# A change to a kernel

A Trainium2 kernel in raw Bass. Each change is traced through the code before it is run; then its result is given, and at the end why.

## The inputs

From the reference program:

~~~python
kernel_name = 'mk_metaformer_d4_conv_nhwc256_r2_9624d7'
~~~

The reference program's inputs, by name, type and shape:

~~~text
x: float32 [8, 32, 32, 128]
L0_conv_w1: float32 [128, 16]
L0_conv_b1: float32 [16]
L0_conv_w2: float32 [16, 128]
L0_conv_b2: float32 [128]
L0_conv_gamma: float32 [128]
L0_conv_beta: float32 [128]
L0_conv_moving_mean: float32 [128]
L0_conv_moving_var: float32 [128]
L0_ffn_gate_w: float32 [128, 8]
L0_ffn_gate_b: float32 [8]
L0_ffn_w1: float32 [8, 128, 512]
L0_ffn_b1: float32 [8, 512]
L0_ffn_w2: float32 [8, 512, 128]
L0_ffn_b2: float32 [8, 128]
L1_conv_W1: float32 [128, 32]
L1_conv_b1: float32 [32]
L1_conv_W2: float32 [32, 72]
L1_conv_b2: float32 [72]
L1_ffn_Wg: float32 [128, 8]
L1_ffn_bg: float32 [8]
L1_ffn_W1: float32 [8, 128, 512]
L1_ffn_b1: float32 [8, 512]
L1_ffn_W2: float32 [8, 512, 128]
L1_ffn_b2: float32 [8, 128]
L2_conv_base_weight: float32 [128, 128]
L2_conv_spline_weight: float32 [128, 128, 9]
L2_conv_spline_scaler: float32 [128, 128]
L2_conv_bn_base_gamma: float32 [128]
L2_conv_bn_base_beta: float32 [128]
L2_conv_bn_base_mean: float32 [128]
L2_conv_bn_base_var: float32 [128]
L2_conv_bn_spline_gamma: float32 [128]
L2_conv_bn_spline_beta: float32 [128]
L2_conv_bn_spline_mean: float32 [128]
L2_conv_bn_spline_var: float32 [128]
L2_ffn_gate_w: float32 [128, 8]
L2_ffn_gate_b: float32 [8]
L2_ffn_W1: float32 [8, 128, 256]
L2_ffn_b1: float32 [8, 256]
L2_ffn_W2: float32 [8, 256, 128]
L2_ffn_b2: float32 [8, 128]
L3_conv_W: float32 [128, 128]
L3_ffn_gate_w: float32 [128, 16]
L3_ffn_gate_b: float32 [16]
L3_ffn_w1: float32 [16, 128, 256]
L3_ffn_w2: float32 [16, 128, 256]
L3_ffn_w3: float32 [16, 256, 128]
~~~

## The kernel

This version passes the check below. Parts that the changes do not touch are left out, as marked.

~~~python
from contextlib import ExitStack
import numpy as np
import concourse.bass as bass
from concourse import mybir
ALU = mybir.AluOpType
ACT = mybir.ActivationFunctionType
AX = mybir.AxisListType
F32 = mybir.dt.float32
BF16 = mybir.dt.bfloat16
I32 = mybir.dt.int32
P = 128
C = 128
B, HH, WW = 8, 32, 32
# ... lines 14 to 35 left out
        self.eng, self.sem, self.before, self.n = eng, sem, before, 0
    def note(self, ins):
        self.n += 1
        ins.then_inc(self.sem.h, 1)
    def settle(self):
        self.eng.wait_ge(self.sem.h, self.before + self.n)
    def link(self, ins):
        self.note(ins)
        self.settle()
# ... lines 45 to 76 left out
        self.rows1 = sb("rows_second_choice", [P, NT, ROW])
# ... lines 78 to 174 left out
    ch.link(dve.scalar_tensor_tensor(out=var4, in0=spare, scalar=4.0 / C, in1=var4, op0=ALU.mult, op1=ALU.add))
def norm_mixer(k, layer):
# ... lines 177 to 185 left out
    def when(name, n):
        return s[name].h, s[name].base + n
    with ExitStack() as ctx, nc.Block() as block:
# ... lines 189 to 206 left out
        def _(dve):
# ... lines 208 to 224 left out
            dve.reciprocal(k.rstd[:], k.rstd[:]).then_inc(s["rstd_ready"].h, 1)
# ... lines 226 to 245 left out
        def _(act):
# ... lines 247 to 251 left out
            def normalise(b):
                for t in range(b * TPB + 3, (b + 1) * TPB, 4):
                    ins = act.activation(k.xn[:, t, :], k.x[:, t, :], ACT.Identity, scale=k.rstd[:, t:t + 1],
                                         bias=k.var4[:, t:t + 1])
                ins.then_inc(s["norm_rest"].h, 1)
# ... lines 257 to 264 left out
            normalise(0)
            for b in range(B):
                if b + 1 < B:
                    normalise(b + 1)
# ... lines 269 to 289 left out
class Router:
# ... lines 291 to 354 left out
    def when(self, name, n):
        return self.s[name].h, self.s[name].base + n
# ... lines 357 to 465 left out
    def norm(self, dve, b):
        k, tiles = self.k, slice(b * TPB, (b + 1) * TPB)
        dve.wait_ge(*self.when("route_root", b + 1))
        dve.reciprocal(k.rstd[:, tiles], k.rstd[:, tiles]).then_inc(self.s["route_rstd"].h, 1)
# ... lines 470 to 475 left out
    def invert(self, dve, b):
        k, tiles = self.k, slice(b * TPB, (b + 1) * TPB)
        dve.wait_ge(*self.when("route_root", b + 1))
        dve.reciprocal(k.rstd[:, tiles], k.rstd[:, tiles]).then_inc(self.s["route_rstd"].h, 1)
# ... lines 480 to 515 left out
    def place(self, dve, b):
# ... lines 517 to 537 left out
        ch.link(dve.reciprocal(w0, wsum[:, 0, :]))
# ... lines 539 to 553 left out
        ch.note(dve.scalar_tensor_tensor(out=self.seg_tmp[:, 0, 0:n], in0=here, scalar=mine, in1=self.seg_step[:, 0:n],
                                         op0=ALU.is_le, op1=ALU.mult, accum_out=tile))
        ch.link(dve.scalar_tensor_tensor(out=self.seg_tmp[:, 1, 0:n], in0=here, scalar=mine, in1=jumps,
                                         op0=ALU.is_le, op1=ALU.mult, accum_out=row))
# ... lines 558 to 585 left out
        ch.link(dve.scalar_tensor_tensor(out=start[:, E:n], in0=whole, scalar=float(P), in1=start[:, 0:E], op0=ALU.mult,
                                         op1=ALU.add))
        ch.note(dve.tensor_tensor_scan(self.seg_end[:], self.seg_ones[:], self.seg_len[:], 0.0, ALU.mult, ALU.add))
        ch.link(dve.tensor_tensor(jump[:], start[:, 1:n + 1], start[:, 0:n], ALU.subtract))
        ch.link(dve.scalar_tensor_tensor(out=jump[:], in0=self.seg_len[:], scalar=float(-P), in1=jump[:], op0=ALU.mult,
                                         op1=ALU.add))
# ... lines 592 to 596 left out
    def keep_sum(self, act, b):
        k, tiles = self.k, slice(b * TPB, (b + 1) * TPB)
        act.wait_ge(*self.when("mix_turned", b + 1))
        bank = self.fold_bank(b)
        act.activation(k.x[:, tiles, :].rearrange("p t c -> p (t c)"),
                       k.ps[:, bank:bank + 2, :].rearrange("p a n -> p (a n)"), ACT.Copy).then_inc(self.s["sum_kept"].h, 1)
    def root(self, act, b):
        k, tiles = self.k, slice(b * TPB, (b + 1) * TPB)
        act.wait_ge(*self.when("add_step", (b + 1) * self.stat_ops))
        act.activation(k.rstd[:, tiles], k.var4[:, tiles], ACT.Sqrt, bias=k.eps5,
                       scale=0.25).then_inc(self.s["route_root"].h, 1)
    def normalise(self, act, b):
        k = self.k
        act.wait_ge(*self.when("route_rstd", 2 * b + 2))
        for t in range(b * TPB, (b + 1) * TPB):
            ins = act.activation(k.rows0[:, t, 0:C], k.x[:, t, :], ACT.Identity, scale=k.rstd[:, t:t + 1],
                                 bias=k.var4[:, t:t + 1])
        ins.then_inc(self.s["rows_ready"].h, 1)
    def keep_rows(self, act, b):
        k, tiles = self.k, slice(b * TPB, (b + 1) * TPB)
        act.wait_ge(*self.when("rows_turned", b + 1))
        if b:
            act.wait_ge(*self.when("logits_ready", b))
        act.activation(self.turned[:], k.ps[:, self.BANK_A:self.BANK_B + 1, :].rearrange("p a n -> p (a n)"),
                       ACT.Copy).then_inc(self.s["rows_kept"].h, 1)
        if self.K == 2:
            act.activation(k.rows1[:, tiles, 0:C], k.rows0[:, tiles, 0:C], ACT.Copy).then_inc(self.s["rows_copied"].h, 1)
    def exp(self, act, b):
        act.wait_ge(*self.when("choose_step", (b + 1) * self.choose_ops))
        if b:
            act.wait_ge(*self.when("slots_ready", self.K * b))
        act.activation(self.exo[:], self.ex[:], ACT.Exp).then_inc(self.s["exp_ready"].h, 1)
# ... lines 629 to 655 left out
    def scalar_between(self, act, b, n, after):
        for step, part in zip(after, (self.root, self.keep_rows, self.exp)):
# ... lines 658 to 683 left out
    first = k.wts[:, 0:E * wide].rearrange("p (e f) -> p e f", e=E)
    second = k.wts[:, E * wide:E * wide + E * F].rearrange("p (e j c) -> p e j c", e=E, j=F // P)
    return first, second
RING = 16
TAILS = [
    dict(pe=(0, 4, 5, 7), dve=(0, 2, 6, 8, 9), act=(2, 4, 7), send=8),
    dict(pe=(0, 4, 5, 8), dve=(0, 2, 6, 9, 10), act=(2, 4, 7), send=9),
    dict(pe=(0, 6, 8, 12), dve=(0, 3, 9, 13, 14), act=(3, 6, 10), send=12),
    dict(pe=(0, 6, 8, 12), dve=(0, 3, 9, 13, 14), act=(3, 6, 10), send=12),
]
class Experts:
    PSX, PSH, PSY = 0, 2, 4
    HB = 4
    def __init__(self, k, layer, ctx, route):
        nc, f = k.nc, FFN[layer]
        self.k, self.layer, self.f, self.route, self.tail = k, layer, f, route, TAILS[layer]
        self.E, self.K, self.F = E, K, F = f["E"], f["K"], f["F"]
        self.T = N * K // P + E
        self.J = J = F // P
        self.gated, self.guard = f["gated"], f["guard"]
        self.wide = wide = 2 * F if f["gated"] else F
        self.b1, self.b2 = (None, None) if f["gated"] else (ffn_inputs(k, layer)[3], ffn_inputs(k, layer)[5])
        self.first, self.second = expert_weight_views(k, layer)
        self.vector_copies = not f["gated"] and not f["guard"]
        self.split = (route.first_tiles - 1) // RING
        names = ("x_turned", "x_copied", "w_copied", "hidden_ready", "act_ready", "gated_ready", "y_ready", "y_read", "y_guarded",
                 "guard_step", "bias_columns", "bias_rows", "bias_weighted")
        self.s = {n: k.sem(n) for n in names}
        self.s_row = [k.sem(f"slot_rows{r}") for r in range(RING)]
        self.s_out = [k.sem(f"results_sent{r}") for r in range(RING)]
        self.loads = 16 * len(expert_weight_loads(k, layer))
        self.uses = [len(range(r, self.T, RING)) for r in range(RING)]
        taken = {0: 0, 1: 0}
        def room(rows, a, n):
            at = taken[rows]
            taken[rows] += a * n
            assert taken[rows] <= route.first_images * TPB * ROW
            return k.flat((k.rows0, k.rows1)[rows])[:, at:at + a * n].rearrange("p (a n) -> p a n", n=n)
        self.rt, self.ys = room(1, RING, ROW), room(1, RING, C)
        self.xt, self.wc, self.hs = room(0, 2, C), room(0, 2, wide), room(0, self.HB, F)
        self.gs = room(0, self.HB, F) if f["gated"] else self.hs
        if f["guard"]:
            self.gm = room(0, 6, C)
            self.carry = ctx.enter_context(nc.sbuf_tensor("guard_carry", [P, 2], F32))
        if self.b2 is not None:
            self.b2rows, self.wb = room(0, E, C), room(0, 4, C)
            self.bcol = ctx.enter_context(nc.sbuf_tensor(f"bias_columns_{layer}", [P, E * J], F32))
    def when(self, name, n):
        return self.s[name].h, self.s[name].base + n
    def result_bank(self, u):
        return self.k.ps[:, self.PSY + u % 2, 0:C]
    def expert_of(self, eng, t):
        return eng.value_load(self.k.tile_expert[0:1, bass.ds(t, 1)], min_val=0, max_val=self.E - 1)
    def weights_here(self, eng):
        sem = self.k.sem("weights_loaded")
        eng.wait_ge(sem.h, sem.base + self.loads)
    def tiles(self, eng, step):
        for u in range(RING):
            step(u, u, False)
        with eng.Fori(1, self.split) as g:
            for u in range(RING):
                step(g * RING + u, u, False)
        eng.wait_ge(*self.route.when("table_loaded", 64))
        groups = self.T // RING
        if groups - 1 > self.split:
            with eng.Fori(self.split, groups - 1) as g:
                for u in range(RING):
                    step(g * RING + u, u, False)
        for t in range((groups - 1) * RING, self.T):
            step(t, t % RING, t == self.T - 1)
    def sync_early(self, sp):
        if self.b1 is not None:
            sp.dma_start(self.bcol[:], self.b1.rearrange("e (j h) -> h (e j)", h=P),
                         allow_slow_non_contiguous=True).then_inc(self.s["bias_columns"].h, 16)
    def sync(self, sp):
        k, route = self.k, self.route
        def load(t, u):
            row = sp.value_load(k.tile_row[0:1, bass.ds(t, 1)], min_val=0, max_val=self.E * REGION)
            if past(t, RING):
                sp.wait_ge(self.s_out[u].h, self.s_out[u].base + (t - u) * (16 // RING))
# ... lines 764 to 774 stand in the diff
                for u in range(RING):
                    load(g * RING + u, u)
        sp.wait_ge(*route.when("pads_ready", 1))
        for u in range(RING):
            load(padding * RING + u, u)
            if u % (RING // self.E) == 0:
                route.send_pad(sp, u * self.E // RING)
        if self.split > padding + 1:
            with sp.Fori(padding + 1, self.split) as g:
                for u in range(RING):
                    load(g * RING + u, u)
        route.load_table(sp, 1)
        sp.wait_ge(*route.when("rows_sent", 16 * TPB * self.K * B))
        sp.wait_ge(*route.when("pads_sent", 16 * self.E))
        with sp.Fori(self.split, self.T // RING) as g:
            for u in range(RING):
                load(g * RING + u, u)
        for t in range(self.T // RING * RING, self.T):
            load(t, t % RING)
    def tensor(self, pe):
        k, f, route, s_row = self.k, self.f, self.route, self.s_row
        def turn_rows(t, u):
            pe.wait_ge(s_row[u].h, s_row[u].base + (t - u) * (16 // RING) + 16)
            pe.transpose(k.ps[:, self.PSX + u % 2, 0:P], self.rt[:, u, 0:C], k.ident[:]).then_inc(self.s["x_turned"].h, 1)
        def hidden(t, u):
            pe.wait_ge(*self.when("x_copied", t + 1))
            if not self.vector_copies:
                pe.wait_ge(*self.when("w_copied", t + 1))
            for j in range(self.wide // P):
                ins = pe.matmul(k.ps[:, self.PSH + u % 2, j * P:(j + 1) * P], self.wc[:, u % 2, j * P:(j + 1) * P],
                                self.xt[:, u % 2, :], start=True, stop=True)
            ins.then_inc(self.s["hidden_ready"].h, 1)
        def result(t, u):
            e = self.expert_of(pe, t)
            pe.wait_ge(*self.when("gated_ready" if self.gated else "act_ready", t + 1))
            if past(t, 2):
                pe.wait_ge(*self.when("y_read", t - 1))
            for j in range(self.J):
                ins = pe.matmul(self.result_bank(u), self.gs[:, u % self.HB, j * P:(j + 1) * P],
                                self.second[:, bass.ds(e, 1), j, :].rearrange("p a c -> p (a c)"),
                                start=(j == 0), stop=(j == self.J - 1))
            ins.then_inc(self.s["y_ready"].h, 1)
        back, rows, gate, rank = self.tail["pe"]
        def step(t, u, last):
            at = t if isinstance(t, int) else -1
            if not last:
                turn_rows(t + 1, (u + 1) % RING)
            if at == rows:
                route.turn_rows(pe, B - 1)
            if at == gate:
                route.gate(pe, B - 1)
            if at == rank:
                route.rank(pe, B - 1)
            if at == 2 and route.halves:
                pe.wait_ge(*route.half_added(B - 1, 1))
            if at == 2 and route.folded:
                pe.wait_ge(*route.when("sum_kept", B))
            if past(t, 2):
                result(t - 2, (u - 2) % RING)
            hidden(t, u)
        if not route.folded:
            route.turn_back(pe, B - 1)
        self.weights_here(pe)
        turn_rows(0, 0)
        self.tiles(pe, step)
        result(self.T - 2, (self.T - 2) % RING)
        result(self.T - 1, (self.T - 1) % RING)
    def scalar(self, act):
        k, f, route = self.k, self.f, self.route
        def copy_weights(t, u):
            e = self.expert_of(act, t)
            if past(t, 2):
                act.wait_ge(*self.when("hidden_ready", t - 1))
            act.activation(self.wc[:, u % 2, :], self.first[:, bass.ds(e, 1), :].rearrange("p a f -> p (a f)"),
                           ACT.Copy).then_inc(self.s["w_copied"].h, 1)
        def activate(t, u):
            if not self.gated:
                e = self.expert_of(act, t)
            act.wait_ge(*self.when("hidden_ready", t + 1))
            if self.gated:
# ... lines 855 to 868 left out
        root, keep, exp = self.tail["act"]
        def step(t, u, last):
# ... lines 871 to 873 left out
            if at == root:
                route.root(act, B - 1)
                if route.scalar_norm:
                    route.normalise(act, B - 1)
            if at == keep:
                route.keep_rows(act, B - 1)
            if at == exp:
                route.exp(act, B - 1)
            activate(t, u)
        if route.folded:
            route.keep_sum(act, B - 1)
# ... lines 885 to 894 left out
        k, f, route = self.k, self.f, self.route
# ... lines 896 to 972 left out
        k, route, T = self.k, self.route, self.T
# ... lines 974 to 1004 left out
def mixer_fractal(k):
    nc, i = k.nc, k.ins
    RED = i["L0_conv_w1"].shape[1]
    names = ("mix_loaded", "mix_v", "mix_range", "mix_allmax", "mix_logs", "mix_contrast", "mix_squares", "mix_energy",
             "mix_sq1", "mix_bn", "mix_prep", "mix_zeroed", "mix_mm", "mix_excite", "mix_sig", "mix_root", "mix_excited", "mix_sim", "mix_used", "mix_minus")
    s = {n: k.sem(n) for n in names}
    def when(name, n):
        return s[name].h, s[name].base + n
# ... lines 1013 to 1017 left out
    energy = k.mixed.rearrange("p (b n) -> p b n", b=B)
    with ExitStack() as ctx, nc.Block() as block:
# ... lines 1020 to 1035 left out
        def log_of(b, j):
            if j in (0, 3) or b % 2:
                return logs[:, j, :]
            return (energy if j == 1 else slope)[:, B - 1, :]
# ... lines 1040 to 1052 left out
        exc = sb("excite", [P, B])
# ... lines 1054 to 1066 left out
        def fold_late(pe, b):
            pe.wait_ge(*when("mix_used", b + 1))
            for t in range(TPB):
                ins = pe.matmul(place_of(b, t), energy[:, b, t * P:(t + 1) * P], minus[:], start=False, stop=True,
                                skip_group_check=True)
            return ins
        route = Router(k, 0, ctx, None, None, room=w[:, 8192:10024], scalar_norm=True, folded=fold_late)
# ... lines 1074 to 1079 left out
            sp.dma_start(w2[:], i["L0_conv_w2"]).then_inc(s["mix_loaded"].h, 16)
            sp.dma_start(b1[:], i["L0_conv_b1"].rearrange("(c a) -> c a", a=1)).then_inc(s["mix_loaded"].h, 16)
            sp.wait_ge(*when("mix_loaded", 16 * 8))
            sp.wait_ge(*when("mix_logs", 4 * B))
            ex.sync_early(sp)
            route.load_gate(sp)
            route.load_weights(sp)
            ex.sync(sp)
        BOX = 9
        PRE = 6
        def picture(v):
            return v.rearrange("p (h w) -> p h w", w=WW)
        @block.vector
        def _(dve):
            ch = Chain(dve, s["mix_v"], s["mix_v"].base)
            dve.tensor_scalar(minus[:], k.ident[:], -1.0, None, ALU.mult).then_inc(s["mix_minus"].h, 1)
            ch.note(dve.tensor_reduce(rng[:, 0, :], inner, AX.XY, ALU.max))
            ch.link(dve.tensor_reduce(rng[:, 1, :], inner, AX.XY, ALU.min))
            dve.tensor_scalar(rng[:, 1, :], rng[:, 1, :], -1.0, None, ALU.mult).then_inc(s["mix_range"].h, 1)
            bnc = Chain(dve, s["mix_bn"], s["mix_bn"].base)
            dve.wait_ge(*when("mix_loaded", 16 * 8))
            dve.wait_ge(*when("mix_sq1", 1))
            bnc.link(dve.reciprocal(bn[:, 1:2], bn[:, 0:1]))
            bnc.link(dve.tensor_tensor(bn[:, 1:2], bn[:, 1:2], vec[:, 1:2], ALU.mult))
            bnc.link(dve.tensor_tensor(bn[:, 2:3], bn[:, 1:2], vec[:, 3:4], ALU.mult))
            bnc.note(dve.tensor_tensor(bn[:, 2:3], vec[:, 2:3], bn[:, 2:3], ALU.subtract))
            bnc.note(dve.tensor_scalar(bn[:, 3:4], bn[:, 1:2], slope_scale, None, ALU.mult))
            dve.wait_ge(*when("mix_allmax", 1))
            ch.link(dve.tensor_tensor(inv[:], rngall[:, 0, :], rngall[:, 1, :], ALU.add))
            ch.link(dve.tensor_scalar(inv[:], inv[:], 1e-7, None, ALU.add))
            ch.link(dve.reciprocal(inv[:], inv[:]))
            ch.link(dve.tensor_scalar(lowest[:], rngall[:, 1, :], -1.0, None, ALU.mult))
            assert ch.n == PRE
            def make_slope(b):
                dve.wait_ge(*when("mix_squares", 5 * b + 3))
                dve.scalar_tensor_tensor(out=slope[:, b, :], in0=contrast[0], scalar=3.0, in1=slope[:, b, :], op0=ALU.mult,
                                         op1=ALU.add, accum_out=sums[:, b:b + 1]).then_inc(s["mix_sim"].h, 1)
            def make_energy(b):
                c2 = Chain(dve, s["mix_energy"], s["mix_energy"].base + b * 3)
                dve.wait_ge(*when("mix_squares", 5 * b + 4))
                c2.link(dve.tensor_tensor(sqr[0], sqr[0], sqr[1], ALU.add))
                c2.link(dve.tensor_tensor(sqr[0], sqr[0], sqr[2], ALU.add))
                dve.wait_ge(*when("mix_squares", 5 * (b + 1)))
                c2.link(dve.tensor_tensor(energy[:, b, :], sqr[0], energy[:, b, :], ALU.mult))
            for b in range(B):
                ch = Chain(dve, s["mix_v"], s["mix_v"].base + PRE + b * BOX)
                if b == 0:
                    dve.wait_ge(*when("mix_zeroed", 1))
                ch.link(dve.tensor_scalar(inner[:, b], inner[:, b], lowest[:, b:b + 1], inv[:, b:b + 1],
                                          ALU.subtract, ALU.mult))
                def across(out, src, shift):
                    cols = out.shape[2]
                    ch.link(dve.tensor_tensor(out, src[:, :, 0:cols], src[:, :, shift:shift + cols], ALU.add))
                def down(out, src, shift):
                    rows = out.shape[1]
                    ch.link(dve.tensor_tensor(out, src[:, 0:rows, :], src[:, shift:shift + rows, :], ALU.add))
                across(wide2[:, 1:33, :], ch4[:, b, 1:33, :], 1)
                if b:
                    dve.wait_ge(*when("mix_logs", 4 * b - 1))
                down(s2[:, :, 2:35], wide2, 1)
                across(wide4[:, 2:35, :], s2, 2)
                if b:
                    dve.wait_ge(*when("mix_logs", 4 * b - 3))
                down(s4[:, :, 4:39], wide4, 2)
                if b:
                    make_slope(b - 1)
                across(wide8[:, 4:39, :], s4, 4)
                if b:
                    dve.wait_ge(*when("mix_logs", 4 * b - 2))
                down(s8[:, 0:39, 0:39], wide8, 4)
                if b:
                    dve.wait_ge(*when("mix_contrast", 3 * b))
                across(wide16, s8, 8)
                down(s16, wide16, 8)
                assert ch.n == BOX
                if b:
                    make_energy(b - 1)
            make_slope(B - 1)
            dve.wait_ge(*when("mix_sim", B))
            dve.tensor_scalar(sq[:], sums[:], slope_scale / IMG, None, ALU.mult).then_inc(s["mix_prep"].h, 1)
            c2 = Chain(dve, s["mix_sim"], s["mix_sim"].base + B)
            def invert_norm(b):
                dve.wait_ge(*when("mix_root", 2 * b + 2))
# ... lines 1163 to 1173 stand in the diff
            for b in range(B):
                at = energy[:, b, :]
# ... lines 1176 to 1183 stand in the diff
                if b:
                    route.choose(dve, b - 1)
                if b + 1 < B:
                    difference(b + 1)
                if b:
                    route.place(dve, b - 1)
            ex.vector(dve)
        @block.gpsimd
        def _(pool):
            pool.wait_ge(*when("mix_range", 1))
            pool.partition_all_reduce(rngall[:].rearrange("p a b -> p (a b)"), rng[:].rearrange("p a b -> p (a b)"), P,
                                      bass.bass_isa.ReduceOp.max).then_inc(s["mix_allmax"].h, 1)
            route.send_most(pool)
            ex.gpsimd(pool)
        @block.scalar
        def _(act):
            views = (s2[:, 1:33, 3:35], s4[:, 2:34, 6:38], s8[:, 4:36, 4:36], s16)
            act.wait_ge(*when("mix_loaded", 16 * 8))
            act.activation(bn[:, 0:1], vec[:, 4:5], ACT.Sqrt, bias=k.eps3).then_inc(s["mix_sq1"].h, 1)
            act.activation(w[:, 0:taken], k.zeros[:, 0:1].to_broadcast([P, taken]), ACT.Copy).then_inc(s["mix_zeroed"].h, 1)
            def log(b, j):
                act.wait_ge(*when("mix_v", PRE + b * BOX + 1 + 2 * (j + 1)))
                if b and j == 0:
                    act.wait_ge(*when("mix_contrast", 3 * b))
                act.activation(log_of(b, j).rearrange("p (h w) -> p h w", w=WW), views[j], ACT.Ln,
                               bias=k.eps7).then_inc(s["mix_logs"].h, 1)
            def square(b, j, scale):
                if b and j < 2:
                    act.wait_ge(*when("mix_energy", 3 * b - 2 * j))
                act.wait_ge(*when("mix_contrast", 3 * b + (1, 0, 2).index(j) + 1))
                act.activation(sqr[j], contrast[j], ACT.Square, scale=scale).then_inc(s["mix_squares"].h, 1)
            def square_two(b):
                square(b, 1, 0.5 ** 0.5)
                act.activation(slope[:, b, :], contrast[1], ACT.Copy).then_inc(s["mix_squares"].h, 1)
                square(b, 0, 0.5 ** 0.5)
            def square_slope(b):
                act.wait_ge(*when("mix_sim", b + 1))
                act.activation(energy[:, b, :], slope[:, b, :], ACT.Square, scale=norm_scale).then_inc(s["mix_squares"].h, 1)
            for b in range(B):
                if b:
                    square_two(b - 1)
                log(b, 1)
                log(b, 2)
                if b:
                    square(b - 1, 2, 0.5)
                log(b, 0)
                log(b, 3)
                if b:
                    square_slope(b - 1)
            def roots(b):
                act.wait_ge(*when("mix_energy", 3 * (b + 1)))
                act.activation(energy[:, b, :], energy[:, b, :], ACT.Sqrt).then_inc(s["mix_root"].h, 1)
                act.wait_ge(*when("mix_root", 2 * b + 1))
                act.activation(energy[:, b, :], energy[:, b, :], ACT.Identity, bias=k.eps7).then_inc(s["mix_root"].h, 1)
            def gates(b):
                if b >= 2:
                    act.wait_ge(*when("mix_used", b - 1))
                act.activation(sqr[b % 2], slope[:, b, :], ACT.Sigmoid, scale=bn[:, 3:4],
# ... lines 1242 to 1247 stand in the diff
                               scale=exc[:, b:b + 1]).then_inc(s["mix_excited"].h, 1)
            square_two(B - 1)
# ... lines 1250 to 1277 stand in the diff
            pe.wait_ge(*when("mix_minus", 1))
            plus = k.ident[:]
            terms = {1: ((plus, 2), (minus[:], 1)), 0: ((plus, 3), (minus[:], 0)),
                     2: ((plus, 3), (plus, 0), (minus[:], 2), (minus[:], 1))}
            for b in range(B):
                pe.wait_ge(*when("mix_logs", 4 * b + 2))
                for n, (j, parts) in enumerate(terms.items()):
                    if b:
                        pe.wait_ge(*when("mix_squares", 5 * (b - 1) + 2 + n))
                    if n == 1:
                        pe.wait_ge(*when("mix_logs", 4 * b + 4))
                        if b:
                            pe.wait_ge(*when("mix_sim", b))
                    for half in range(2):
                        for m, (weights, scale) in enumerate(parts):
                            ins = pe.matmul(k.ps[:, 2 * j + half, :], weights,
                                            log_of(b, scale)[:, half * BANK:(half + 1) * BANK],
                                            start=(m == 0), stop=(m == len(parts) - 1))
                    ins.then_inc(s["mix_contrast"].h, 1)
            pe.wait_ge(*when("mix_loaded", 16 * 8))
            pe.wait_ge(*when("mix_prep", 1))
            pe.wait_ge(*when("mix_squares", 5 * (B - 1) + 3))
            pe.matmul(k.ps[0:RED, 0, 0:B], w1[:], sq[:], start=True, stop=True).then_inc(s["mix_mm"].h, 1)
            pe.wait_ge(*when("mix_excite", 1))
            pe.matmul(k.ps[:, 1, 0:B], w2[:], hid[:], start=True, stop=True).then_inc(s["mix_mm"].h, 1)
            pe.wait_ge(*when("mix_squares", 5 * B))
            fold_early(pe, 0)
            for b in range(B):
                route.turn_back(pe, b)
                if b:
                    route.rank(pe, b - 1)
                if b + 1 < B:
                    fold_early(pe, b + 1)
                    route.turn_rows(pe, b)
                    route.gate(pe, b)
            ex.tensor(pe)
    ex.done()
    route.done()
def mixer_involution(k):
    nc, i = k.nc, k.ins
    RED = i["L1_conv_W1"].shape[1]
    TAPS = 9
    GROUPS = i["L1_conv_W2"].shape[1] // TAPS
    GC = C // GROUPS
    PER = 2 * TAPS
    names = ("inv_loaded", "inv_prep", "inv_bias", "inv_ones", "inv_hidden", "inv_part", "inv_rest", "inv_kernel", "inv_product",
             "inv_sum", "inv_stored")
    s = {n: k.sem(n) for n in names}
    loads = 16 * (4 * 2 + 2)
    PREP = 1 + 5 + 8 + 3 + 1
    def when(name, n):
        return s[name].h, s[name].base + n
    ch4 = k.ch[:].rearrange("p (b h w) -> p b h w", b=B, h=34)
    with ExitStack() as ctx, nc.Block() as block:
        def sb(name, shape, dt=F32):
            return ctx.enter_context(nc.sbuf_tensor(name, shape, dt))
        tail = slice(7 * TPB * ROW, 7 * TPB * ROW + 2 * BANK)
        hidden_parts = k.flat(k.rows0)[:, tail].bitcast(BF16).rearrange("p (x a n) -> p x a n", x=2, a=2)
        hid_a, hid_b = hidden_parts[:, 0], hidden_parts[:, 1]
        rest = sb("hidden_rest", [P, BANK])
        prods = [k.flat(k.rows1)[:, tail][:, 0:BANK], k.flat(k.rows1)[:, tail][:, BANK:2 * BANK]]
        used = 2 * FFN[1]["E"] * FFN[1]["F"]
        spans = k.wts[:, used:used + TAPS * C].bitcast(BF16).rearrange("p (x n) -> p x n", x=2)
        span_a, span_b = spans[:, 0], spans[:, 1]
        gather = k.wts[:, used + TAPS * C:used + 2 * TAPS * C].rearrange("p (t c) -> p t c", t=TAPS)
        left = used + 2 * TAPS * C
        mixed_first = k.wts[:, left:left + IMG]
        prods.append(k.wts[:, left + IMG:left + IMG + BANK])
        prods.append(sb("last_product", [P, BANK])[:])
        bias_row = k.flat(k.rows1)[0:1, 0:TAPS * C]
        def mixed(b):
            return mixed_first if b == 0 else k.ch[:, (b - 1) * 34 * 34:(b - 1) * 34 * 34 + IMG]
        route = Router(k, 1, ctx, mixed, lambda b: (s["inv_stored"], s["inv_stored"].base + 2 * (b + 1)))
        ex = Experts(k, 1, ctx, route)
        w1 = sb("reduce_w", [P, RED])
        w1r = sb("reduce_w_four_times", [P, 4, RED])
        w2 = sb("span_w", [P, GROUPS * TAPS])
        w2p = sb("span_w_parts", [P, 5, GROUPS * TAPS], BF16)
        b2row = sb("span_b_row", [1, GROUPS * TAPS])
        b1 = sb("reduce_b", [P, 1])
# ... lines 1358 to 1431 left out
        def _(act):
# ... lines 1433 to 1450 left out
            for b in range(B):
                if b:
                    route.root(act, b - 1)
                bias(b, 1)
                if b:
                    route.keep_rows(act, b - 1)
                store(b, 0)
                if b:
                    route.exp(act, b - 1)
# ... lines 1460 to 1520 left out
def mixer_spline(k):
# ... lines 1522 to 1529 left out
    def when(name, n):
        return s[name].h, s[name].base + n
    with ExitStack() as ctx, nc.Block() as block:
# ... lines 1533 to 1550 left out
        route = Router(k, 2, ctx, lambda b: k.ch[:, b * IMG:(b + 1) * IMG],
                       lambda b: (s["spl_mixed"], s["spl_mixed"].base + b + 1))
# ... lines 1553 to 1572 left out
        def _(dve):
# ... lines 1574 to 1591 left out
            for j in range(2):
                g, bt, mn = (vec[:, 4 * j + a:4 * j + a + 1] for a in range(3))
                ch.link(dve.reciprocal(bn[:, j, 1:2], bn[:, j, 0:1]))
# ... lines 1595 to 1605 left out
            ch.note(dve.reciprocal(rng[:, 2:3], rng[:, 1:2]))
# ... lines 1607 to 1635 left out
        def _(act):
# ... lines 1637 to 1644 left out
            for b in range(B):
                if b:
                    route.root(act, b - 1)
# ... lines 1648 to 1652 left out
                if b:
                    route.keep_rows(act, b - 1)
                    route.exp(act, b - 1)
# ... lines 1656 to 1695 left out
def mixer_attention(k):
# ... lines 1697 to 1700 left out
    def when(name, n):
        return s[name].h, s[name].base + n
# ... lines 1703 to 1706 left out
    with ExitStack() as ctx, nc.Block() as block:
# ... lines 1708 to 1712 left out
        route = Router(k, 3, ctx, None, lambda b, h: when("att_y", b * PER + (h + 1) * KEYS),
                       halves=lambda h: k.ps[:, 4 + h, :])
# ... lines 1715 to 1733 left out
        def _(act):
# ... lines 1735 to 1738 left out
            def root(b):
                v = ssq[:, b * TPB:(b + 1) * TPB]
                act.wait_ge(*when("att_norm", 2 * b + 1))
                act.activation(v, v, ACT.Sqrt).then_inc(s["att_root"].h, 1)
# ... lines 1743 to 1750 left out
            for b in range(B):
                if b + 1 < B:
                    norms(b + 1)
                root(b)
# ... lines 1755 to 1765 left out
        def _(dve):
# ... lines 1767 to 1773 left out
            for b in range(B):
# ... lines 1775 to 1781 left out
                dve.reciprocal(v, v).then_inc(s["att_norm"].h, 1)
# ... lines 1783 to 1900 left out
~~~

## The check

Each version is built for the chip and then run in the instruction-level simulator with its race detector on. The run must end, and the outputs must be finite and agree with the reference within bounds. A version can fail by a data race, a semaphore race, a deadlock, NaN or inf, wrong values, a read of memory that it has not written, or a refusal by the build. The simulator fills memory that was never written with NaN and refuses most reads of bytes that still belong to an earlier tile.

## Change 1, to the kernel above

~~~diff
--- before.py
+++ after.py
@@ -764,11 +764,12 @@
             sp.dma_start(self.rt[:, u, :], k.dispatched[bass.ds(row, P), :]).then_inc(self.s_row[u].h, 16)
         route.load_table(sp, 0)
         sp.wait_ge(*route.when("rows_sent", 16 * TPB * self.K * route.first_images))
-        for u in range(RING):
-            load(u, u)
+        load(0, 0)
         if self.b2 is not None:
             sp.dma_start(self.b2rows.rearrange("p e c -> p (e c)"),
                          self.b2.rearrange("e c -> (e c)").partition_broadcast(P)).then_inc(self.s["bias_rows"].h, 16)
+        for u in range(1, RING):
+            load(u, u)
         padding = min(2, self.split - 1)
         if padding > 1:
             with sp.Fori(1, padding) as g:
@@ -1163,11 +1164,11 @@
                 c2.note(dve.reciprocal(energy[:, b, :], energy[:, b, :]))
             def difference(b):
                 dve.wait_ge(*when("mix_excited", b + 1))
+                dve.wait_ge(*when("mix_sig", 2 * b + 1))
                 if b:
                     dve.wait_ge(*when("mix_used", b))
                 c2.note(dve.tensor_tensor(logs[:, 1, :], logs[:, 2 + b % 2, :], sqr[b % 2], ALU.subtract))
             invert_norm(0)
-            invert_norm(1)
             make_energy(B - 1)
             route.reset(dve)
             difference(0)
@@ -1176,8 +1177,7 @@
                 if b:
                     route.add(dve, b - 1)
                     route.invert(dve, b - 1)
-                    if b + 1 < B:
-                        invert_norm(b + 1)
+                    invert_norm(b)
                 dve.wait_ge(*when("mix_sig", 2 * b + 2))
                 c2.link(dve.tensor_tensor(at, slope[:, b, :], at, ALU.mult))
                 dve.tensor_tensor(at, at, logs[:, 1, :], ALU.mult).then_inc(s["mix_used"].h, 1)
@@ -1242,6 +1242,7 @@
                                bias=bn[:, 2:3]).then_inc(s["mix_sig"].h, 1)
                 act.wait_ge(*when("mix_sig", 2 * b + 1))
                 act.activation(slope[:, b, :], slope[:, b, :], ACT.Square, scale=norm_scale).then_inc(s["mix_sig"].h, 1)
+            def excite(b):
                 if b >= 2:
                     act.wait_ge(*route.when("mix_turned", b - 1))
                 act.activation(picture(logs[:, 2 + b % 2, :]), inner[:, b], ACT.Copy,
@@ -1250,28 +1251,31 @@
             roots(0)
             square(B - 1, 2, 0.5)
             square_slope(B - 1)
-            roots(1)
             act.wait_ge(*when("mix_mm", 1))
             act.activation(hid[:], k.ps[0:RED, 0, 0:B], ACT.Relu, bias=b1[:]).then_inc(s["mix_excite"].h, 1)
             act.wait_ge(*when("mix_bn", 5))
             act.wait_ge(*when("mix_mm", 2))
             act.activation(exc[:], k.ps[:, 1, 0:B], ACT.Sigmoid, bias=vec[:, 0:1]).then_inc(s["mix_excite"].h, 1)
             act.wait_ge(*when("mix_excite", 2))
+            excite(0)
             act.wait_ge(*when("mix_energy", 3 * B))
             gates(0)
-            for b in range(B):
-                if b:
-                    route.root(act, b - 1)
-                    route.normalise(act, b - 1)
-                    route.keep_rows(act, b - 1)
-                if b + 2 < B:
-                    roots(b + 2)
+            gates(1)
+            excite(1)
+            roots(1)
+            route.keep_sum(act, 0)
+            for b in range(1, B):
+                route.root(act, b - 1)
+                route.normalise(act, b - 1)
+                if b + 1 < B:
+                    excite(b + 1)
+                route.keep_rows(act, b - 1)
                 if b + 1 < B:
                     gates(b + 1)
-                if b:
-                    route.exp(act, b - 1)
+                route.exp(act, b - 1)
                 if b + 1 < B:
                     route.keep_sum(act, b)
+                    roots(b + 1)
             ex.scalar(act)
         @block.tensor
         def _(pe):
~~~

### Trace

1. Inventory.
- Hunk 1, `Experts.sync`: `load(0, 0)` comes first, then the `b2rows` DMA (`bias_rows`, +16), then `load(u, u)` for u = 1 to 15. It touches `rt`, `s_row`, `b2rows`.
- Hunk 2, vector: `difference(b)` gains `wait_ge(mix_sig, 2b+1)`. The early `invert_norm(1)` is gone.
- Hunk 3, vector loop: for b ≥ 1, `invert_norm(b)` replaces `invert_norm(b + 1)`. It touches `energy[:, b, :]`, `mix_root`, and `c2` on `mix_sim`.
- Hunk 4, scalar: the tail of `gates` becomes `excite(b)`, which writes `logs[:, 2 + b % 2, :]` and increments `mix_excited`.
- Hunk 5, scalar schedule: `excite(0)` runs before the `mix_energy` wait. `gates(1)`, `excite(1)`, `roots(1)` and `keep_sum(0)` come before a loop over b = 1 to 7, and `roots(b+1)` comes last in each trip.

2. Hunk 1. Does the moved DMA lose a guard? Both orders sit after `sp.wait_ge(rows_sent, ...)`. Each ring slot still gets one +16 on its own `s_row[u]`, and `bias_rows` still gets 16. `room` gives `rt` space in `rows1` and `b2rows` space in `rows0`, so the two destinations do not overlap. No wait names the relative order of these DMAs. Harmless.

3. `excite(0)` earlier: does anyone still read `logs[:, 2, :]`? `log_of(7, 2)` is `logs[:, 2, :]`, because 7 is odd, and the PE contrast matmuls read it. ACT has already passed `square(B - 1, 2, 0.5)`, which waits for `mix_contrast` 3·7+3 = 24, the last contrast group. `logs[:, 3, :]` for `excite(1)` is covered by the same wait. The input `exc` is covered by `wait_ge(mix_excite, 2)`. `inner[:, 0]` was finished before the `mix_v` waits inside `log`. Closed by the wait for 24.

4. `excite(b')` for b' ≥ 2 now precedes `gates(b')`, so the `mix_used` wait no longer stands in front of it. Is the overwritten slot free? `excite(2)` waits for `mix_turned` 1. `fold_late(pe, 0)` waits for `mix_used` 1, and it is the `folded` hook of the router. The turn code is left out, but the names put it inside `turn_back(0)`. `mix_used` 1 follows a `c2.link` issued after the noted `difference(0)`, so that read of `logs[:, 2, :]` is finished. The body of `fold_early` is not shown; `turn_back(0)` follows `fold_early(pe, 0)` on PE, and matmuls complete in program order. The middle trip b' = 5 waits for `mix_turned` 4, which implies `mix_used` 4 and `difference(3)` finished. The last, b' = 7, waits for 6. No fault shows.

5. `difference(b)` reads `sqr[b % 2]`, formerly covered because `mix_excited` came after `mix_sig` 2b+1. Now `excite(0)` comes first, and the added wait `mix_sig` ≥ 2b+1 covers the sigmoid: 1 for b = 0, 3 for b = 1, 15 for b = 7. The writer side: `gates(0)` follows `wait_ge(mix_energy, 3 * B)` = 24, so `make_energy(7)` has released `sqr[0]` and `sqr[1]`; `gates(1)` comes after it. `gates(2)` still waits for `mix_used` 1. Good on both sides.

6. Counts and cycles. `roots` runs for 0, 1, then 2 to 7: eight calls, 16 increments. `gates` and `excite` run for 0, 1, then 2 to 7. `keep_sum` runs for 0, then 1 to 6, and `ex.scalar` does 7. Trip b = 1: DVE passes `route.add(0)` and `invert(0)`, then wants `mix_root` 4, given by `roots(1)` before `keep_sum(0)`. ACT `keep_sum(0)` wants `mix_turned` 1, which needs `mix_used` 1; DVE gives that in trip 0 after `mix_sig` 2. `keep_sum(1)` needs `mix_used` 2, which DVE reaches with `mix_sig` 4 from `gates(1)`. Trip b = 2: `invert_norm(2)` wants `mix_root` 6, given by `roots(2)` at the end of ACT trip 1. Trip 7 wants 16, given by `roots(7)` at the end of ACT trip 6. No cycle among the printed waits.

7. Now the moved reciprocal. `invert_norm(b)` waits for `mix_root` 2b+2, then issues `c2.note(dve.reciprocal(energy[:, b, :], energy[:, b, :]))`. `note` increments and does not wait. The next DVE lines in trip b ≥ 1 are `dve.wait_ge(*when("mix_sig", 2 * b + 2))` and `c2.link(dve.tensor_tensor(at, slope[:, b, :], at, ALU.mult))`, with `at = energy[:, b, :]`. Does anything make the product wait for the reciprocal? `link` issues the product first and settles afterwards, so its settle is too late. `mix_sig` 4 (b = 1) comes from ACT `gates(1)`; ACT waits there on nothing that the reciprocal raises, and those increments may already be present. The reciprocal's only increment is on the `mix_sim` chain, and no printed ACT wait asks for such a value. The two are adjacent DVE compute instructions, one writing `energy[:, 1, :]` and the next reading and writing the same bytes.

8. Does the engine order suffice? "VectorE: DVE Perf Modes" in the Trainium skill says the drain does not make a same-engine read-after-write safe without a semaphore, and reports stale tails measured. FIFO issue therefore does not close it.

9. Compare the old schedule and trip 0. Previously `invert_norm(b + 1)` was noted in trip b ahead of that trip's `c2.link`, whose settle covered the reciprocal one trip before its reader. In trip 0 of the new version, `invert_norm(0)` is followed by the links of `make_energy(B - 1)`; those settle on later DVE instructions of a FIFO queue, so that reader is protected. The unprotected pair first appears in trip 1 and recurs through trip 7.

10. Weighing. The counts balance, no cycle appears, and the ACT-side moves are covered. The missing settle between the reciprocal of `energy[:, b, :]` and its product is present on every schedule from b = 1. Values might come out right in simulation, but the race detector compares ordering, and nothing orders this pair. The forecast is a data race on `energy[:, 1, :]` between two vector instructions.

Verdict before the run: it fails with a data race (chance of passing: 4 in 100).

### Result

The version failed with a data race.

~~~text
RaceCondition: Single-core race (core 0)
READ(rows_second_choice) without proper synchronization with prior op WRITE(rows_second_choice) which is DVE instruction #286, but this READ is only synchronized with DVE instructions through #283.
Prior Instruction I-1782 : DVE Reciprocal wait:S[mix_root]>=4 out=[dt.float32@rows_second_choice_set+1024:[[8320, 128], [1, 1024]]] in=[dt.float32@rows_second_choice_set+1024:[[8320, 128], [1, 1024]]]  update:S[mix_sim]++1
Current Instruction I-1784 : DVE TensorTensor wait:S[mix_sig]>=4 out=[dt.float32@rows_second_choice_set+1024:[[8320, 128], [1, 1024]]] in=[dt.float32@rows_first_choice_set+1040:[[8320, 128], [1, 1024]], dt.float32@rows_second_choice_set+1024:[[8320, 128], [1, 1024]]] op=AluOpType.mult  update:S[mix_sim]++1
~~~

## Trying a fix

Step 7 found this fault: I-1782, waiting for `mix_root` 4, is the noted reciprocal of `invert_norm(1)`; I-1784, waiting for `mix_sig` 4, is the product that reads offset 1024. The repair settles in `invert_norm`, which covers every trip.

~~~diff
--- before.py
+++ after.py
@@ -1162,5 +1162,5 @@
             def invert_norm(b):
                 dve.wait_ge(*when("mix_root", 2 * b + 2))
-                c2.note(dve.reciprocal(energy[:, b, :], energy[:, b, :]))
+                c2.link(dve.reciprocal(energy[:, b, :], energy[:, b, :]))
             def difference(b):
                 dve.wait_ge(*when("mix_excited", b + 1))
~~~

Each reciprocal is now waited for before the product in its trip reads the same bytes. `link` adds no increment, so the `mix_sim` counts stay, and the vector engine waits only for its own earlier increments, so no new cycle arises. The earlier waits on `mix_excited`, `mix_sig`, `mix_turned` and `mix_used` still cover the reused slots. The remaining risk is a second fault in left-out lines; a pass is likely. Chance of passing: 88 in 100.

The patched version passed the check.

The run confirms that settling in `invert_norm` removes the reported race and that no second fault in the check was hidden behind it; the patched version was not run on a chip. The patch cures the fault and keeps every hunk. It also makes the vector engine wait for the reciprocal of `invert_norm(0)` before `make_energy(B - 1)`, which the product of trip 0 did not need; a `c2.settle()` just before the product for b ≥ 1 would have left that wait out (not run).

## Why change 1 failed

The rule is in the `Chain` code: `note` only increments, and only `settle` makes DVE wait. Before the change, the reciprocal of image 1 stood ahead of the links of `make_energy(B - 1)` and of trip 0's `c2.link`, which counts it.

Harm on a chip is unclear (not run). The measured stale cases on the VectorE page are a [P,1] scalar operand and a read starting in the tail just written; here both instructions walk the same columns from the start.

The trace in hindsight. The forecast was right. Step 7 decided it, by asking what makes the product wait for the reciprocal. Step 9 is false in part: "Previously `invert_norm(b + 1)` was noted in trip b ahead of that trip's `c2.link`" holds only for images 2 to 7. `invert_norm(1)`, whose bytes raced, stood before the loop. Steps 4 and 6 rested on left-out lines: both on `turn_back` calling `fold_late`, and step 4 also on the body of `fold_early`. The patched version keeps all the other moves, so the doubts of steps 2 to 6 (ring loads, `excite` before `gates`, the `keep_sum` cycle) are settled for the check, though no run tested those hunks singly.

To carry over. When a noted (not settled) DVE instruction is moved closer to its consumer on the same engine, check which later settle used to stand between the two, and whether one still does; a wait on another engine's semaphore replaces it only if that engine's increment comes after a wait for the noted instruction or for a later one on DVE.
